# A change to a kernel

A Trainium2 kernel in raw Bass. Each change is traced through the code before it is run; then its result is given, and at the end why.

## The inputs

From the reference program:

~~~python
kernel_name = 'mk_adj_preln_d1_adj_512_30dd0a'
_drawn_inputs = setup_inputs
def setup_inputs(seed: int = 0):
    np.random.seed(seed)
    _w = jnp.asarray
    def _rec_inputs():
        import jax
        import jax.numpy as jnp
        _gk = jax.random.key(seed)
        x = -0.0002928 + 1 * jax.random.normal(jax.random.fold_in(_gk, 1), (16, 1024, 512), jnp.float32)
        _a = jax.random.bernoulli(jax.random.fold_in(_gk, 2), 0.03125, (1024, 1024))
        _af = _a.astype(jnp.float32)
        adj = _af
        return x, adj
    x, adj = _rec_inputs()
    def _L0_gnn_setup():
        import jax, jax.numpy as jnp
        import numpy as np
        B, N, D, H = (4, 2048, 512, 8)
        HD = D // H
        key = jax.random.key(seed)
        ks = jax.random.split(key, 10)
        x = jax.random.normal(ks[0], (B, N, D), dtype=jnp.float32)
        adj = (jax.random.uniform(ks[1], (N, N)) < 0.1).astype(jnp.float32)
        s = 1.0 / np.sqrt(D)
        Wq = jax.random.normal(ks[2], (D, D), dtype=jnp.float32) * s
        Wk = jax.random.normal(ks[3], (D, D), dtype=jnp.float32) * s
        Wv = jax.random.normal(ks[4], (D, D), dtype=jnp.float32) * s
        Wo = jax.random.normal(ks[5], (D, D), dtype=jnp.float32) * s
        bq = jnp.zeros((D,), jnp.float32)
        bk = jnp.zeros((D,), jnp.float32)
        bv = jnp.zeros((D,), jnp.float32)
        bo = jnp.zeros((D,), jnp.float32)
        return {'x': x, 'adj': adj, 'Wq': Wq, 'bq': bq, 'Wk': Wk, 'bk': bk, 'Wv': Wv, 'bv': bv, 'Wo': Wo, 'bo': bo}
    _L0_gnn_all = _L0_gnn_setup()
    _L0_gnn_in = {k: v for k, v in _L0_gnn_all.items() if k in ('Wq', 'bq', 'Wk', 'bk', 'Wv', 'bv', 'Wo', 'bo', )}
    del _L0_gnn_all
    return {
        "x": x,
        "adj": adj,
        "L0_gnn_Wq": _L0_gnn_in["Wq"],
        "L0_gnn_bq": _L0_gnn_in["bq"],
        "L0_gnn_Wk": _L0_gnn_in["Wk"],
        "L0_gnn_bk": _L0_gnn_in["bk"],
        "L0_gnn_Wv": _L0_gnn_in["Wv"],
        "L0_gnn_bv": _L0_gnn_in["bv"],
        "L0_gnn_Wo": _L0_gnn_in["Wo"],
        "L0_gnn_bo": _L0_gnn_in["bo"],
    }
def setup_inputs(seed=0):
    import zlib
    import numpy as np
    out = dict(_drawn_inputs(seed))
    spreads = {'L0_gnn_bq': (0.0, 0.8),
     'L0_gnn_bk': (0.0, 0.8),
     'L0_gnn_bv': (0.0, 0.1),
     'L0_gnn_bo': (0.0, 0.1)}
    factors = {}
    for name, (base, spread) in spreads.items():
        noise = np.random.default_rng([zlib.crc32(name.encode()), seed]).standard_normal(out[name].shape)
        drawn = base * np.exp(spread * noise) if base else spread * noise
        out[name] = jnp.asarray(drawn.astype(out[name].dtype))
    for name, factor in factors.items():
        out[name] = (out[name] * factor).astype(out[name].dtype)
    return out
~~~

## The kernel

This version passes the check below. Parts that the changes do not touch are left out, as marked.

~~~python
from contextlib import ExitStack
import concourse.bass as bass
from concourse import mybir
ALU = mybir.AluOpType
ACT = mybir.ActivationFunctionType
F32 = mybir.dt.float32
F32R = mybir.dt.float32r
BF16 = mybir.dt.bfloat16
# ... lines 9 to 18 stand in the diff
        self.H = heads
        self.HD = self.D // heads
        self.C = self.D // P
        self.T = self.N // P
        self.PAIRS = heads // 2
        self.HALVES = self.N // BANK
        assert self.HD == 64 and self.N == 1024 and self.D == BANK and self.PAIRS == self.C
def after(eng, sem, count):
    if isinstance(count, int) and count <= 0:
        return
    eng.wait_ge(sem, count)
def wait_apart(eng, sem, count, passed):
    eng.wait_ge(sem, count)
    eng.sem_inc(passed, 1)
def halves(n=2):
    return [(h, slice(h * BANK, (h + 1) * BANK)) for h in range(n)]
def project_stage(nc, sh, ctx_outer, io, scratch, keep):
    x, adj, Wq, bq, Wk, bk, Wv, bv, Wo, bo = io
    qk_d, v_d = scratch
    mask, maskT, Wo_hi, Wo_lo, bo_bc, ident, identb = keep
    B, C, T, PAIRS = sh.B, sh.C, sh.T, sh.PAIRS
    J = 2 * PAIRS
    with ExitStack() as ctx:
        def sb(name, shape, dt):
            return ctx.enter_context(nc.sbuf_tensor(name, shape, dt))
        def sem(name):
            return ctx.enter_context(nc.semaphore(name))
# ... lines 46 to 51 stand in the diff
        lo_out = sb("lo_out", [P, 2, sh.N], F32R)
        v_out = sb("v_out", [P, PAIRS, T, P], F32)
        bv_bc = sb("bv_bc", [P, sh.D], F32)
        bqk = sb("bqk", [P, PAIRS, 2], F32)
# ... lines 56 to 64 left out
        nmr = sb("nmr", [P, T], F32)
        tp = ctx.enter_context(nc.psum_tensor("tp", [P, 2, BANK], F32))
        qk_ps = ctx.enter_context(nc.psum_tensor("qk_ps", [P, 2, sh.N], F32))
# ... lines 68 to 74 stand in the diff
        identb_made = sem("identb_made")
        bias_scaled = sem("bias_scaled")
        w_hi_made = sem("w_hi_made")
        w_lo_made = sem("w_lo_made")
        adj_turned = sem("adj_turned")
        maskT_made = sem("maskT_made")
        mask_made = sem("mask_made")
# ... lines 82 to 96 left out
        W_raw = [xs[:, 0:C, :], xs[:, C:2 * C, :], v_flat[:, 0], v_flat[:, 1]]
        W_scale = [1.0 / 8.0, 1.0, 1.0, 1.0]
        LN_OPS = 2 * T + 7
        block = ctx.enter_context(nc.Block())
        @block.sync
# ... lines 102 to 116 stand in the diff
                    sp.dma_start(xs[:, :, :], x[b + 1].rearrange("(t p) n -> p t n", p=P)).then_inc(x_loaded, 16)
                for j in range(J):
                    sp.wait_ge(qk_hi_made, b * J + (j + 1))
                    sp.dma_start(qk_d[b, j // 2, 2 * (j % 2)], hi_out[:, j % 2, :].bitcast(F32)).then_inc(qk_stored[j % 2], 16)
                    sp.wait_ge(qk_lo_made, b * J + (j + 1))
                    sp.dma_start(qk_d[b, j // 2, 2 * (j % 2) + 1], lo_out[:, j % 2, :].bitcast(F32)).then_inc(qk_stored[j % 2], 16)
                sp.wait_ge(v_made, b * T + T)
                sp.dma_start(v_d[b].rearrange("a p n -> p a n"),
# ... lines 125 to 128 left out
            for i in range(2):
                sp.wait_ge(qk_stored[i], 32 * (J // 2) * B)
            sp.wait_ge(v_stored, 16 * B)
        @block.gpsimd
        def _(pool):
# ... lines 134 to 138 left out
        def _(act):
# ... lines 140 to 142 left out
            def relu_ln(b):
# ... lines 144 to 146 left out
                for t in range(T):
                    nc.scalar.activation(xs[:, t, :], xs[:, t, :], ACT.Relu, bias=nmr[:, t:t + 1],
                                         scale=rstd[:, t:t + 1]).then_inc(h_made, 1)
# ... lines 150 to 165 left out
        def _(dve):
# ... lines 167 to 176 left out
            def layer_norm(b):
                at = b * LN_OPS
                dve.wait_ge(x_loaded, b * 16 + 16)
                for t in range(T):
                    nc.vector.bn_stats(stats[:, t, :], xs[:, t, :]).then_inc(ln_steps, 1)
                wait_apart(dve, ln_steps, at + T, stats_passed)
                for t in range(T):
                    nc.vector.bn_aggr(mv[:, t, :], stats[:, t, :]).then_inc(ln_steps, 1)
                dve.wait_ge(ln_steps, at + 2 * T)
                nc.vector.tensor_scalar(ve[:, :], mv[:, :, 1], EPS, None, ALU.add).then_inc(ln_steps, 1)
                dve.wait_ge(ln_steps, at + 2 * T + 1)
                nc.vector.reciprocal(rv[:, :], ve[:, :]).then_inc(ln_steps, 1)
                dve.wait_ge(sqrt_made, b + 1)
                nc.vector.tensor_tensor(t1[:, :], y0[:, :], y0[:, :], ALU.mult).then_inc(ln_steps, 1)
                dve.wait_ge(ln_steps, at + 2 * T + 3)
                nc.vector.tensor_tensor(t2[:, :], t1[:, :], ve[:, :], ALU.mult).then_inc(ln_steps, 1)
                dve.wait_ge(ln_steps, at + 2 * T + 4)
                nc.vector.tensor_scalar(t3[:, :], t2[:, :], -0.5, 1.5, ALU.mult, ALU.add).then_inc(ln_steps, 1)
                dve.wait_ge(ln_steps, at + 2 * T + 5)
                nc.vector.tensor_tensor(rstd[:, :], y0[:, :], t3[:, :], ALU.mult).then_inc(ln_steps, 1)
# ... lines 197 to 212 stand in the diff
                    cols = slice(t * P, (t + 1) * P)
                    nc.vector.tensor_tensor(hT_lo[:, :, cols], tp[:, t % 2, :].rearrange("p (c n) -> p c n", c=C),
                                            hT_hi[:, :, cols].bitcast(F32), ALU.subtract).then_inc(hT_lo_made, 1)
                for j in range(J):
                    dve.wait_ge(qk_hi_made, b * J + (j + 1))
                    nc.vector.scalar_tensor_tensor(out=lo_out[:, j % 2, :], in0=qk_ps[:, j % 2, :],
                                                   scalar=bqk[:, j // 2, j % 2:j % 2 + 1],
                                                   in1=hi_out[:, j % 2, :].bitcast(F32), op0=ALU.add,
                                                   op1=ALU.subtract).then_inc(qk_lo_made, 1)
                    if j == 2 and not last:
                        layer_norm(b + 1)
                after(dve, v_stored, b * 16)
                for t in range(T):
                    dve.wait_ge(v_ready, b * T + (t + 1))
                    nc.vector.tensor_tensor(v_out[:, :, t, :], v_ps[:, t % 2, :].rearrange("p (a n) -> p a n", a=PAIRS),
                                            bv_bc[:, :].rearrange("p (a n) -> p a n", a=PAIRS),
                                            ALU.add).then_inc(v_made, 1)
            first_then_loop(dve, B, step)
# ... lines 231 to 244 stand in the diff
            def three_passes(out, lhs, rhs, n):
                for c in range(n):
                    for k, (l, r) in enumerate(((0, 0), (0, 1), (1, 0))):
                        mm = pe.matmul(out, lhs(l, c), rhs(r, c), start=(c == 0 and k == 0), stop=(c == n - 1 and k == 2))
                return mm
            hT = (hT_hi, hT_lo)
            def step(b, last):
                for t in range(T):
                    pe.wait_ge(h_made, b * T + (t + 1))
                    after(pe, hT_lo_made, b * T + (t - 1))
                    for c in range(C):
                        mm = pe.transpose(tp[:, t % 2, c * P:(c + 1) * P], xs[:, t, c * P:(c + 1) * P], ident[:, :])
                    mm.then_inc(h_turned, 1)
                for j in range(J):
                    w = (W_hi[j % 2], W_lo[j % 2])
                    after(pe, qk_lo_made, b * J + (j - 1))
                    for h, cols in halves():
                        if j == 0:
                            pe.wait_ge(hT_lo_made, b * T + 4 * (h + 1))
                        mm = three_passes(qk_ps[:, j % 2, cols],
                                          lambda l, c: w[l][:, c, (j // 2) * P:(j // 2 + 1) * P],
                                          lambda r, c: hT[r][:, c, cols], C)
                    mm.then_inc(qk_ready, 1)
                for t in range(T):
                    after(pe, v_made, b * T + (t - 1))
                    mm = three_passes(v_ps[:, t % 2, :], lambda l, c: hT[l][:, c, t * P:(t + 1) * P],
                                      lambda r, c: (W_hi[2], W_lo[2])[r][:, c, :], C)
                    mm.then_inc(v_ready, 1)
            first_then_loop(pe, B, step)
def first_then_loop(eng, count, step):
    step(0, False)
# ... lines 276 to 291 stand in the diff
        def sem(name):
            return ctx.enter_context(nc.semaphore(name))
        k_hl = sb("k_hl", [P, 2, 2, N], F32R)
        q_hh = sb("q_hh", [P, 2, 2, N], F32R)
        k_h1 = sb("k_h1", [P, 2, 2, N], F32R)
        q_lm = sb("q_lm", [P, 2, 2, N], F32R)
        v_sb = sb("v_sb", [P, 2, T, P], F32)
# ... lines 299 to 315 stand in the diff
        qk2_loaded = [sem(f"qk2_loaded{i}") for i in range(2)]
        v_loaded = [sem(f"v_loaded{i}") for i in range(2)]
        x_loaded = [sem(f"x2_loaded{i}") for i in range(RING)]
# ... lines 319 to 333 stand in the diff
        added = sem("added")
        sum_ready = sem("sum_ready")
        log_taken = sem("log_taken")
        recip_ready = sem("recip_ready")
        o_normed = sem("o_normed")
        oT_hi_made = sem("oT_hi_made")
        oT_lo_made = sem("oT_lo_made")
        y_ready = sem("y_ready")
# ... lines 342 to 358 stand in the diff
                for dst, rows, s in ((q_hh, lo, QHI), (k_hl, lo, KHI), (q_hh, hi, QHI), (k_hl, hi, KLO)):
# ... lines 360 to 394 stand in the diff
            nc.gpsimd.memset(pieces[:, :, :, :], 0.0).then_inc(consts, 1)
            nc.gpsimd.memset(ones[:, :], 1.0).then_inc(consts, 1)
            pool.wait_ge(consts, 2)
            nc.gpsimd.memset(k_h1[HD:P, :, :, :].bitcast(F32), 1.0).then_inc(consts, 1)
            nc.gpsimd.memset(q_lm[HD:P, :, :, :].bitcast(F32), 0.0).then_inc(q_lm_zeroed, 1)
            pool.wait_ge(q_lm_zeroed, 1)
            def low_part(n, pair):
                pool.wait_ge(oT_hi_made, n + 1)
                nc.gpsimd.tensor_tensor(oT_lo[:, pair, :], o_sb[:, :], oT_hi[:, pair, :].bitcast(F32),
                                        ALU.subtract).then_inc(oT_lo_made, 1)
            def add_bo(b, i):
# ... lines 406 to 441 stand in the diff
            def copy_o(n):
                act.wait_ge(pv_done, n * T + T)
# ... lines 444 to 590 stand in the diff
                    for hd in range(2):
# ... lines 592 to 670 stand in the diff
            sb("bo_bc", [P, sh.D], F32),
            sb("ident", [P, P], F32),
            sb("identb", [P, P], BF16),
        )
        qk_d = nc.dram_tensor("qk_scratch", [sh.B, sh.PAIRS, 4, P, sh.N], F32).ap()
        v_d = nc.dram_tensor("v_scratch", [sh.B, sh.PAIRS, P, sh.T * P], F32).ap()
        io = (x, adj, Wq, bq, Wk, bk, Wv, bv, Wo, bo)
# ... lines 678 to 680 left out
def kernel(**inputs):
# ... lines 682 to 687 left out
    for name in _INS:
        a = _np.ascontiguousarray(inputs[name])
        arrays[f"in_{name}"] = a
        args.append(nc.dram_tensor(f"in_{name}", a.shape, _mybir.dt.from_np(a.dtype), kind="ExternalInput").ap())
# ... lines 692 to 695 left out
~~~

## The check

Each version is built for the chip and then run in the instruction-level simulator with its race detector on. The run must end, and the outputs must be finite and agree with the reference within bounds. A version can fail by a data race, a semaphore race, a deadlock, NaN or inf, wrong values, a read of memory that it has not written, or a refusal by the build. The simulator fills memory that was never written with NaN and refuses most reads of bytes that still belong to an earlier tile.

## Change 1, to the kernel above

~~~diff
--- before.py
+++ after.py
@@ -9,10 +9,12 @@
 P = 128
 EPS = 1e-5
 NEG = 1e9
+BIG = 2.0 ** 30
 BANK = 512
 MX_OF_STEP = [0, 0, 3, 3, 3, 3, 4, 0]
 MROW_A_STEP, MROW_B_STEP = 5, 7
-OUT_OF_STEP = [0, 0, 0, 2, 2, 1, 2, 1]
+TILES_OF_STEP = [[], [], [], [0, 1], [2, 3], [4], [5, 6], [7]]
+TILES_AFTER_MROW_A = [4, 5, 6, 7]
 class Shapes:
     def __init__(self, x, heads):
         self.B, self.N, self.D = x.shape
@@ -46,6 +48,7 @@
         W_hi = [sb(f"w{n}_hi", [P, C, sh.D], F32R) for n in "qkv"] + [Wo_hi]
         W_lo = [sb(f"w{n}_lo", [P, C, sh.D], F32R) for n in "qkv"] + [Wo_lo]
         xs = sb("xs", [P, T, sh.D], F32)
+        adj_sb = sb("adj_sb", [P, 2, sh.N], F32)
         hT_hi = sb("hT_hi", [P, C, sh.N], F32R)
         hT_lo = sb("hT_lo", [P, C, sh.N], F32R)
         hi_out = sb("hi_out", [P, 2, sh.N], F32R)
@@ -68,7 +71,7 @@
         v_ps = ctx.enter_context(nc.psum_tensor("v_ps", [P, 2, BANK], F32))
         w_loaded = [sem(f"w_loaded{i}") for i in range(4)]
         bias_loaded = sem("bias_loaded")
-        adj_loaded = sem("adj_loaded")
+        adj_loaded = [sem(f"adj_loaded{i}") for i in range(2)]
         x_loaded = sem("x_loaded")
         zeroed = sem("zeroed")
         ident_made = sem("ident_made")
@@ -102,15 +105,18 @@
         def _(sp):
             for i, w in enumerate((Wq, Wk, Wv, Wo)):
                 sp.dma_start(W_raw[i], w.rearrange("(c p) n -> p c n", p=P)).then_inc(w_loaded[i], 16)
-                if i == 1:
-                    sp.dma_start(mask[:, :, :], adj.rearrange("(t p) n -> p t n", p=P)).then_inc(adj_loaded, 16)
             with nc.allow_non_contiguous_dma(reason="two vectors of 512, once"):
                 sp.dma_start(bqk[:, :, 0], bq.rearrange("(c p) -> p c", p=P)).then_inc(bias_loaded, 16)
                 sp.dma_start(bqk[:, :, 1], bk.rearrange("(c p) -> p c", p=P)).then_inc(bias_loaded, 16)
             sp.dma_start(bv_bc[:, :], bv.rearrange("(a n) -> a n", a=1).partition_broadcast(P)).then_inc(bias_loaded, 16)
             sp.dma_start(bo_bc[:, :], bo.rearrange("(a n) -> a n", a=1).partition_broadcast(P)).then_inc(bias_loaded, 16)
-            sp.wait_ge(w_lo_made, 2)
-            sp.dma_start(xs[:, :, :], x[0].rearrange("(t p) n -> p t n", p=P)).then_inc(x_loaded, 16)
+            for t in range(T):
+                if t == 2:
+                    sp.wait_ge(w_lo_made, 2)
+                    sp.dma_start(xs[:, :, :], x[0].rearrange("(t p) n -> p t n", p=P)).then_inc(x_loaded, 16)
+                after(sp, maskT_made, 2 * (t - 1))
+                after(sp, mask_made, t - 1)
+                sp.dma_start(adj_sb[:, t % 2, :], adj[t * P:(t + 1) * P, :]).then_inc(adj_loaded[t % 2], 16)
             def step(b, last):
                 if not last:
                     sp.wait_ge(h_turned, b * T + T)
@@ -197,16 +203,16 @@
                 dve.wait_ge(ln_steps, at + 2 * T + 6)
                 nc.vector.scalar_tensor_tensor(out=nmr[:, :], in0=mv[:, :, 0], scalar=-1.0, in1=rstd[:, :],
                                                op0=ALU.mult, op1=ALU.mult).then_inc(ln_steps, 1)
-            layer_norm(0)
             for t in range(T):
-                for h, cols in halves():
-                    g = 2 * t + h
-                    dve.wait_ge(adj_turned, g + 1)
-                    nc.vector.tensor_scalar(maskT[:, t, cols], v_ps[:, g % 2, :], -1.0, None,
+                for h in range(2):
+                    dve.wait_ge(adj_turned, 2 * t + h + 1)
+                    nc.vector.tensor_scalar(maskT[:, 4 * h:4 * h + 4, t * P:(t + 1) * P],
+                                            v_ps[:, h, :].rearrange("p (k n) -> p k n", k=4), -1.0, None,
                                             ALU.add).then_inc(maskT_made, 1)
-            for t in range(T):
-                nc.vector.tensor_scalar(mask[:, t, :], mask[:, t, :], -1.0, NEG, ALU.add,
+                nc.vector.tensor_scalar(mask[:, t, :], adj_sb[:, t % 2, :], -1.0, BIG, ALU.add,
                                         ALU.mult).then_inc(mask_made, 1)
+                if t == 1:
+                    layer_norm(0)
             def step(b, last):
                 for t in range(T):
                     dve.wait_ge(hT_hi_made, b * T + (t + 1))
@@ -231,14 +237,13 @@
         @block.tensor
         def _(pe):
             pe.wait_ge(ident_made, 1)
-            pe.wait_ge(adj_loaded, 16)
             for t in range(T):
+                pe.wait_ge(adj_loaded[t % 2], 16 * (t // 2 + 1))
                 for h in range(2):
-                    g = 2 * t + h
-                    after(pe, maskT_made, g - 1)
+                    after(pe, maskT_made, 2 * (t - 1) + h + 1)
                     for i in range(4):
-                        qt = 4 * h + i
-                        mm = pe.transpose(v_ps[:, g % 2, i * P:(i + 1) * P], mask[:, qt, t * P:(t + 1) * P], ident[:, :])
+                        kt = 4 * h + i
+                        mm = pe.transpose(v_ps[:, h, i * P:(i + 1) * P], adj_sb[:, t % 2, kt * P:(kt + 1) * P], ident[:, :])
                     mm.then_inc(adj_turned, 1)
             pe.wait_ge(w_lo_made, 4)
             pe.wait_ge(maskT_made, 2 * T)
@@ -276,16 +281,57 @@
     with eng.Fori(1, count - 1) as b:
         step(b, False)
     step(count - 1, True)
+def weave(base, more):
+    out, done = [], 0
+    for i, item in enumerate(base):
+        out.append(item)
+        upto = len(more) * (i + 1) // len(base)
+        out += more[done:upto]
+        done = upto
+    return out
+def slot_order(T, behind, ahead, outs):
+    items = []
+    j = 0
+    for s in range(T):
+        pairs = [[("st", s, hd), ("exp", s, hd)] + ([("acc", s, hd)] if s else []) for hd in range(2)]
+        w = [("w", s, h) for h in range(2)] if s or behind else []
+        mx = []
+        for _ in range(MX_OF_STEP[s] if ahead else 0):
+            mx.append([("mx", j)] + ([("split", j // T)] if j % T == T - 1 else []))
+            j += 1
+        base = pairs[0] + sum(mx[:1], []) + pairs[1] + w[:1] + sum(mx[1:2], []) + w[1:] + sum(mx[2:], [])
+        if behind and s == 0:
+            base += [("copy_o",)]
+        if behind and s == 1:
+            base += [("sum",), ("recip",)]
+        if behind and s == 2:
+            base += [("norm",), ("high",)]
+        if behind and s == 3:
+            base = [("low",)] + base
+        if ahead and s == MROW_A_STEP:
+            items += pairs[0] + [("mrow", 0), ("keep", 0)]
+            base = base[len(pairs[0]):]
+        more = [("out", i, c) for i in (TILES_OF_STEP[s] if outs else []) for c in range(4)]
+        if more:
+            base = weave(base, more)
+            for i in TILES_OF_STEP[s]:
+                base.insert(base.index(("out", i, 0)), ("bo", i))
+                base.insert(base.index(("out", i, 3)) + 1, ("add", i))
+        if ahead and s == MROW_B_STEP:
+            base += [("mrow", 1), ("keep", 1)]
+        items += base
+    return items
 def attend_stage(nc, sh, io, scratch, keep, out):
     x = io[0]
     qk_d, v_d = scratch
     mask, maskT, Wo_hi, Wo_lo, bo_bc, ident, identb = keep
     B, N, D, T, PAIRS, HD = sh.B, sh.N, sh.D, sh.T, sh.PAIRS, sh.HD
-    U = 2 * T
+    HT = 2 * T
     MROWS = 3
     KB_ROWS = HD + MROWS
     ADDS = 2 * (T - 1)
-    RING = 2
+    RING = 4
+    NS = B * PAIRS
     with ExitStack() as ctx:
         def sb(name, shape, dt):
             return ctx.enter_context(nc.sbuf_tensor(name, shape, dt))
@@ -299,17 +345,18 @@
         probs = sb("probs", [P, 2, 2, N], F32)
         acc = sb("acc", [P, 2, N], F32)
         o_sb = sb("o_sb", [P, N], F32)
+        rsum = sb("rsum", [P, N], F32)
         oT_hi = sb("oT_hi", [P, PAIRS, N], F32R)
         oT_lo = sb("oT_lo", [P, PAIRS, N], F32R)
         xy = sb("xy", [P, RING, D], F32)
         ones = sb("ones", [P, HD], F32)
         qmax = sb("qmax", [P, 2, T], F32)
+        empty = sb("empty", [P, 2, T], F32)
         rest = sb("rest", [P, 2, T], F32)
         pieces = sb("pieces", [P, 2, T, KB_ROWS + 1], BF16)
         def pb(name, cols):
             return ctx.enter_context(nc.psum_tensor(name, [P, cols], F32))
-        mx_ps = pb("mx_ps", N)
-        st_ps = pb("st_ps", N)
+        sc_ps = [pb(f"sc_ps{i}", N) for i in range(2)]
         o_ps = pb("o_ps", N)
         misc = pb("misc", N)
         qk_loaded = [sem(f"qk_loaded{i}") for i in range(2)]
@@ -319,15 +366,13 @@
         y_stored = [sem(f"y_stored{i}") for i in range(RING)]
         consts = sem("consts")
         q_lm_zeroed = sem("q_lm_zeroed")
-        mx_ready = sem("mx_ready")
-        mx_taken = sem("mx_taken")
+        sc_ready = sem("sc_ready")
+        sc_read = sem("sc_read")
         mx_passed = sem("mx_passed")
         stores_passed = sem("stores_passed")
         m_steps = sem("m_steps")
         mrow_ready = sem("mrow_ready")
         mrow_kept = sem("mrow_kept")
-        st_ready = sem("st_ready")
-        st_masked = sem("st_masked")
         exp_done = sem("exp_done")
         pv_done = sem("pv_done")
         o_copied = sem("o_copied")
@@ -342,17 +387,35 @@
         xbo_made = sem("xbo_made")
         y_made = sem("y_made")
         block = ctx.enter_context(nc.Block())
-        NS = B * PAIRS
-        LOOP = 4
-        before = [sum(MX_OF_STEP[:s]) for s in range(T)]
-        outs_before = [sum(OUT_OF_STEP[:s]) for s in range(T)]
-        def is_last(n):
-            return isinstance(n, int) and n == NS - 1
-        def is_first(n):
-            return isinstance(n, int) and n == 0
+        orders = {
+            "first": slot_order(T, False, True, False),
+            "outs": slot_order(T, True, True, True),
+            "plain": slot_order(T, True, True, False),
+            "last": slot_order(T, True, False, False),
+        }
+        def kind_of(n, p):
+            if isinstance(n, int) and n in (0, NS - 1):
+                return "first" if n == 0 else "last"
+            return "outs" if p == 0 else "plain"
+        def items_of(n, p):
+            k = 0
+            for item in orders[kind_of(n, p)]:
+                yield item, k
+                k += item[0] in ("st", "mx")
+        def unit_of(n, p, item):
+            return next(k for i, k in items_of(n, p) if i == item)
+        UNITS = 2 * HT
+        LEAD = HT
+        def every_slot(eng, slot):
+            slot(0, 0, 0, 0)
+            with eng.Fori(0, B - 1) as b:
+                for i in range(1, PAIRS + 1):
+                    slot(b * PAIRS + i, i % PAIRS, b * 2 + i // 2, b)
+            for n in range(NS - 3, NS):
+                slot(n, n % PAIRS, n // 2, B - 1)
         @block.sync
         def _(sp):
-            def load(b, pair, par, n, v_too=True):
+            def load(b, pair, par, n):
                 src = lambda i: qk_d[b, pair, i].rearrange("(h p) n -> p h n", h=2)
                 lo, hi = slice(0, HD), slice(HD, P)
                 QHI, QLO, KHI, KLO = range(4)
@@ -360,35 +423,35 @@
                     sp.dma_start(dst[rows, par].bitcast(F32), src(s)).then_inc(qk_loaded[par], 16)
                 for dst, s in ((k_h1, KHI), (q_lm, QLO)):
                     sp.dma_start(dst[lo, par].bitcast(F32), src(s)).then_inc(qk2_loaded[par], 16)
-                if v_too:
-                    after(sp, pv_done, n * T - T)
-                    sp.dma_start(v_sb[:, par].rearrange("p t n -> p (t n)"), v_d[b, pair]).then_inc(v_loaded[par], 16)
+                after(sp, pv_done, n * T - T)
+                sp.dma_start(v_sb[:, par].rearrange("p t n -> p (t n)"), v_d[b, pair]).then_inc(v_loaded[par], 16)
+            def load_x(b, i):
+                sp.dma_start(xy[:, i % RING, :], x[b, i * P:(i + 1) * P, :]).then_inc(x_loaded[i % RING], 16)
             def outs(b):
-                for i in range(T + RING):
-                    if i < T:
-                        if i >= RING:
-                            sp.wait_ge(y_made, b * T + (i - RING + 1))
-                            sp.dma_start(out[b, (i - RING) * P:(i - RING + 1) * P, :], xy[:, i % RING, :]).then_inc(y_stored[i % RING], 16)
-                            sp.wait_ge(y_stored[i % RING], b * (16 * T // RING) + 16 * (i // RING))
-                        sp.dma_start(xy[:, i % RING, :], x[b, i * P:(i + 1) * P, :]).then_inc(x_loaded[i % RING], 16)
-                    else:
-                        sp.wait_ge(y_made, b * T + (i - RING + 1))
-                        sp.dma_start(out[b, (i - RING) * P:(i - RING + 1) * P, :], xy[:, i % RING, :]).then_inc(y_stored[i % RING], 16)
+                for i in range(RING):
+                    load_x(b, i)
+                for i in range(T):
+                    sp.wait_ge(y_made, b * T + (i + 1))
+                    sp.dma_start(out[b, i * P:(i + 1) * P, :], xy[:, i % RING, :]).then_inc(y_stored[i % RING], 16)
+                    if i >= 1 and i - 1 + RING < T:
+                        sp.wait_ge(y_stored[(i - 1) % RING], b * (16 * T // RING) + 16 * ((i - 1) // RING + 1))
+                        load_x(b, i - 1 + RING)
                 for i in range(RING):
                     wait_apart(sp, y_stored[i], (b + 1) * (16 * T // RING), stores_passed)
             load(0, 0, 0, 0)
-            def slot(n, p, b_next, b_prev):
-                if not is_last(n):
-                    after(sp, st_ready, n * U)
-                    load(b_next, (p + 1) % PAIRS, (p + 1) % 2, n + 1)
-                if p == 0 and not is_first(n):
-                    outs(b_prev)
-            slot(0, 0, 0, 0)
-            with sp.Fori(0, B - 1) as b:
-                for i in range(1, LOOP + 1):
-                    slot(b * PAIRS + i, i % PAIRS, b if i < 3 else b + 1, b)
-            for n in range(NS - 3, NS):
-                slot(n, n % PAIRS, B - 1, B - 1)
+            def slot(n, p, half, b):
+                kind = kind_of(n, p)
+                if kind != "last":
+                    if kind != "first":
+                        sp.wait_ge(sc_ready, n * UNITS + LEAD)
+                    load(next_batch(n, p, b), (p + 1) % PAIRS, (p + 1) % 2, n + 1)
+                if kind == "outs":
+                    outs(b)
+            def next_batch(n, p, b):
+                if isinstance(n, int):
+                    return (n + 1) // PAIRS
+                return b + 1 if p in (0, PAIRS - 1) else b
+            every_slot(sp, slot)
             outs(B - 1)
         @block.gpsimd
         def _(pool):
@@ -406,36 +469,29 @@
                 pool.wait_ge(x_loaded[i % RING], b * (16 * T // RING) + 16 * (i // RING + 1))
                 nc.gpsimd.tensor_tensor(xy[:, i % RING, :], xy[:, i % RING, :], bo_bc[:, :],
                                         ALU.add).then_inc(xbo_made, 1)
-            def slot(n, p, b_prev):
-                for t in range(1, T):
-                    if p == 0 and not is_first(n):
-                        for i in range(outs_before[t], outs_before[t] + OUT_OF_STEP[t]):
-                            add_bo(b_prev, i)
-                    for hd in range(2):
-                        pool.wait_ge(exp_done, n * U + (2 * t + hd + 1))
+            def slot(n, p, half, b):
+                for item, _ in items_of(n, p):
+                    if item[0] == "acc":
+                        _, t, hd = item
+                        pool.wait_ge(exp_done, n * HT + (2 * t + hd + 1))
                         if t == 1:
                             after(pool, sum_ready, n)
-                            ins = (probs[:, 0, hd, :], probs[:, 1, hd, :])
+                            first = probs[:, 0, hd, :]
                         else:
                             pool.wait_ge(added, n * ADDS + (2 * (t - 2) + hd + 1))
-                            ins = (acc[:, hd, :], probs[:, t % 2, hd, :])
-                        nc.gpsimd.tensor_tensor(acc[:, hd, :], ins[0], ins[1], ALU.add).then_inc(added, 1)
-                    if t == 3 and not is_first(n):
+                            first = acc[:, hd, :]
+                        nc.gpsimd.tensor_tensor(acc[:, hd, :], first, probs[:, t % 2, hd, :], ALU.add).then_inc(added, 1)
+                    if item[0] == "low":
                         low_part(n - 1, (p - 1) % PAIRS)
-            slot(0, 0, 0)
-            with pool.Fori(0, B - 1) as b:
-                for i in range(1, LOOP + 1):
-                    slot(b * PAIRS + i, i % PAIRS, b)
-            for n in range(NS - 3, NS):
-                slot(n, n % PAIRS, B - 1)
+                    if item[0] == "bo":
+                        add_bo(b, item[1])
+            every_slot(pool, slot)
             low_part(NS - 1, PAIRS - 1)
             for i in range(T):
                 add_bo(B - 1, i)
         @block.scalar
         def _(act):
-            def exp(n, s, hd):
-                act.wait_ge(st_masked, n * U + (2 * s + hd + 1))
-                nc.scalar.activation(probs[:, s % 2, hd, :], probs[:, s % 2, hd, :], ACT.Exp).then_inc(exp_done, 1)
+            nc.scalar.preload_act_table_set("natural_log_exp_and_others")
             def keep_mrows(n, par, hd):
                 act.wait_ge(mrow_ready, n * 2 + (hd + 1))
                 nc.scalar.copy(q_lm[HD:KB_ROWS, par, hd, :], misc[HD:KB_ROWS, :]).then_inc(mrow_kept, 1)
@@ -444,147 +500,136 @@
                 nc.scalar.copy(o_sb[:, :], o_ps[:, :]).then_inc(o_copied, 1)
             def recip(n):
                 act.wait_ge(sum_ready, n + 1)
-                nc.scalar.activation(misc[:, :], misc[:, :], ACT.Ln).then_inc(log_taken, 1)
+                nc.scalar.activation(rsum[:, :], misc[:, :], ACT.Ln).then_inc(log_taken, 1)
                 act.wait_ge(log_taken, n + 1)
-                nc.scalar.activation(misc[:, :], misc[:, :], ACT.Exp, scale=-1.0).then_inc(recip_ready, 1)
+                nc.scalar.activation(rsum[:, :], rsum[:, :], ACT.Exp, scale=-1.0).then_inc(recip_ready, 1)
             def high_part(n, pair):
                 act.wait_ge(o_normed, n + 1)
                 nc.scalar.copy(oT_hi[:, pair, :], o_sb[:, :]).then_inc(oT_hi_made, 1)
-            def slot(n, p, b_prev):
-                for s in range(T):
-                    exp(n, s, 0)
-                    if s == MROW_B_STEP and not is_last(n):
-                        keep_mrows(n + 1, (p + 1) % 2, 1)
-                    exp(n, s, 1)
-                    if not is_first(n):
-                        if s == 0:
-                            copy_o(n - 1)
-                        if s == 1:
-                            recip(n - 1)
-                        if s == 2:
-                            high_part(n - 1, (p - 1) % PAIRS)
-                    if s == MROW_A_STEP and not is_last(n):
-                        keep_mrows(n + 1, (p + 1) % 2, 0)
+            def slot(n, p, half, b):
+                for item, k in items_of(n, p):
+                    if item[0] == "exp":
+                        _, s, hd = item
+                        act.wait_ge(sc_read, n * UNITS + (LEAD + unit_of(n, p, ("st", s, hd)) + 1))
+                        pr = probs[:, s % 2, hd, :]
+                        nc.scalar.activation(pr, pr, ACT.Exp).then_inc(exp_done, 1)
+                    if item[0] == "copy_o":
+                        copy_o(n - 1)
+                    if item[0] == "recip":
+                        recip(n - 1)
+                    if item[0] == "high":
+                        high_part(n - 1, (p - 1) % PAIRS)
+                    if item[0] == "keep":
+                        keep_mrows(n + 1, (p + 1) % 2, item[1])
             act.wait_ge(q_lm_zeroed, 1)
             keep_mrows(0, 0, 0)
             keep_mrows(0, 0, 1)
-            slot(0, 0, 0)
-            with act.Fori(0, B - 1) as b:
-                for i in range(1, LOOP + 1):
-                    slot(b * PAIRS + i, i % PAIRS, b)
-            for n in range(NS - 3, NS):
-                slot(n, n % PAIRS, B - 1)
+            every_slot(act, slot)
             copy_o(NS - 1)
             recip(NS - 1)
             high_part(NS - 1, PAIRS - 1)
         @block.vector
         def _(dve):
-            def mask_scores(n, s, hd):
-                dve.wait_ge(st_ready, n * U + (2 * s + hd + 1))
+            def mask_scores(n, s, hd, k):
+                dve.wait_ge(sc_ready, n * UNITS + (LEAD + k + 1))
                 after(dve, pv_done, n * T + (s - 1))
-                t = s - 2 if s >= 2 else T + s - 2
-                t = max(t, 1)
+                t = max(s - 2, 1) if s >= 2 else T + s - 2
                 after(dve, added, n * ADDS + (2 * (t - 1) + hd + 1 - (ADDS if s < 2 else 0)))
                 nc.vector.scalar_tensor_tensor(out=probs[:, s % 2, hd, :], in0=maskT[:, s, :], scalar=NEG,
-                                               in1=st_ps[:, :], op0=ALU.mult, op1=ALU.add).then_inc(st_masked, 1)
-            def take_max(n, j):
-                wait_apart(dve, mx_ready, n * U + (j + 1), mx_passed)
-                nc.vector.tensor_tensor_reduce(mx_ps[:, :], mx_ps[:, :], mask[:, j % T, :], 1.0, -3.0e38, ALU.add,
-                                               ALU.max, qmax[:, j // T, j % T:j % T + 1]).then_inc(mx_taken, 1)
-            def split_max(n, hd):
+                                               in1=sc_ps[k % 2][:, :], op0=ALU.mult, op1=ALU.add).then_inc(sc_read, 1)
+            def take_max(at, j, place):
+                wait_apart(dve, sc_ready, at + 1, mx_passed)
+                ps = sc_ps[place][:, :]
+                nc.vector.tensor_tensor_reduce(ps, ps, mask[:, j % T, :], 1.0, -3.0e38, ALU.add, ALU.max,
+                                               qmax[:, j // T, j % T:j % T + 1]).then_inc(sc_read, 1)
+            def split_max(n, hd, at):
                 piece = [pieces[:, hd, :, HD + i] for i in range(MROWS)]
-                at = n * 8 + 4 * hd
-                dve.wait_ge(mx_taken, n * U + T * (hd + 1))
+                q, e = qmax[:, hd, :], empty[:, hd, :]
+                done = n * 12 + 6 * hd
+                dve.wait_ge(sc_read, at)
+                nc.vector.tensor_scalar(e, q, -BIG / 2, BIG - NEG, ALU.is_lt, ALU.mult).then_inc(m_steps, 1)
+                dve.wait_ge(m_steps, done + 1)
+                nc.vector.tensor_tensor(q, q, e, ALU.add).then_inc(m_steps, 1)
+                dve.wait_ge(m_steps, done + 2)
                 after(dve, mrow_ready, n * 2 + (hd - 1))
-                nc.vector.tensor_scalar(piece[0], qmax[:, hd, :], -1.0, None, ALU.mult).then_inc(m_steps, 1)
-                dve.wait_ge(m_steps, at + 1)
-                nc.vector.scalar_tensor_tensor(out=rest[:, hd, :], in0=qmax[:, hd, :], scalar=-1.0, in1=piece[0],
+                nc.vector.tensor_scalar(piece[0], q, -1.0, None, ALU.mult).then_inc(m_steps, 1)
+                dve.wait_ge(m_steps, done + 3)
+                nc.vector.scalar_tensor_tensor(out=rest[:, hd, :], in0=q, scalar=-1.0, in1=piece[0],
                                                op0=ALU.mult, op1=ALU.subtract).then_inc(m_steps, 1)
-                dve.wait_ge(m_steps, at + 2)
+                dve.wait_ge(m_steps, done + 4)
                 nc.vector.tensor_copy(piece[1], rest[:, hd, :]).then_inc(m_steps, 1)
-                dve.wait_ge(m_steps, at + 3)
+                dve.wait_ge(m_steps, done + 5)
                 nc.vector.tensor_tensor(piece[2], rest[:, hd, :], piece[1], ALU.subtract).then_inc(m_steps, 1)
             def norm(n):
                 dve.wait_ge(recip_ready, n + 1)
-                nc.vector.tensor_tensor(o_sb[:, :], o_sb[:, :], misc[:, :], ALU.mult).then_inc(o_normed, 1)
+                nc.vector.tensor_tensor(o_sb[:, :], o_sb[:, :], rsum[:, :], ALU.mult).then_inc(o_normed, 1)
             def add_out(b, i):
                 dve.wait_ge(y_ready, b * T + (i + 1))
                 dve.wait_ge(xbo_made, b * T + (i + 1))
                 nc.vector.tensor_tensor(xy[:, i % RING, :], misc[:, (i % 2) * BANK:(i % 2 + 1) * BANK],
                                         xy[:, i % RING, :], ALU.add).then_inc(y_made, 1)
-            def slot(n, p, b_prev):
-                for s in range(T):
-                    mask_scores(n, s, 0)
-                    js = [] if is_last(n) else list(range(before[s], before[s] + MX_OF_STEP[s]))
-                    for j in js[:1]:
-                        take_max(n + 1, j)
-                    mask_scores(n, s, 1)
-                    for j in js[1:]:
-                        take_max(n + 1, j)
-                        if j == T:
-                            split_max(n + 1, 0)
-                    if js and js[-1] == U - 1:
-                        split_max(n + 1, 1)
-                    if s == 2 and not is_first(n):
+            def slot(n, p, half, b):
+                for item, k in items_of(n, p):
+                    if item[0] == "st":
+                        mask_scores(n, item[1], item[2], k)
+                    if item[0] == "mx":
+                        take_max(n * UNITS + (LEAD + k), item[1], k % 2)
+                    if item[0] == "split":
+                        split_max(n + 1, item[1], n * UNITS + (LEAD + k))
+                    if item[0] == "norm":
                         norm(n - 1)
-                    if p == 0 and not is_first(n):
-                        for i in range(outs_before[s], outs_before[s] + OUT_OF_STEP[s]):
-                            add_out(b_prev, i)
+                    if item[0] == "add":
+                        add_out(b, item[1])
             dve.wait_ge(consts, 1)
-            for j in range(U):
-                take_max(0, j)
+            for j in range(HT):
+                take_max(j, j, j % 2)
                 if j % T == T - 1:
-                    split_max(0, j // T)
-            slot(0, 0, 0)
-            with dve.Fori(0, B - 1) as b:
-                for i in range(1, LOOP + 1):
-                    slot(b * PAIRS + i, i % PAIRS, b)
-            for n in range(NS - 3, NS):
-                slot(n, n % PAIRS, B - 1)
+                    split_max(0, j // T, j + 1)
+            every_slot(dve, slot)
             norm(NS - 1)
             for i in range(T):
                 add_out(B - 1, i)
         @block.tensor
         def _(pe):
-            def query_scores(n, j, par, loads):
+            def query_scores(at, j, place, par):
                 hd, qt = j // T, j % T
-                if j == 0:
-                    pe.wait_ge(qk_loaded[par], loads * 64)
-                after(pe, mx_taken, n * U + j)
+                after(pe, sc_read, at - 1)
                 for h, cols in halves():
-                    mm = pe.matmul(mx_ps[:, cols], q_hh[:, par, hd, qt * P:(qt + 1) * P], k_hl[:, par, hd, cols],
-                                   start=True, stop=True)
-                mm.then_inc(mx_ready, 1)
+                    mm = pe.matmul(sc_ps[place][:, cols], q_hh[:, par, hd, qt * P:(qt + 1) * P],
+                                   k_hl[:, par, hd, cols], start=True, stop=True)
+                mm.then_inc(sc_ready, 1)
             def max_rows(n, hd):
-                pe.wait_ge(m_steps, n * 8 + 4 * (hd + 1))
+                pe.wait_ge(m_steps, n * 12 + 6 * (hd + 1))
                 for qt in range(T):
                     mm = pe.matmul(misc[0:KB_ROWS, qt * P:(qt + 1) * P], pieces[:, hd, qt, 0:KB_ROWS], identb[:, :],
                                    start=True, stop=True)
                 mm.then_inc(mrow_ready, 1)
-            def key_scores(n, s, hd, par, loads):
+            def key_scores(n, s, hd, par, loads, k):
                 if s == 0:
                     pe.wait_ge(mrow_kept, n * 2 + (hd + 1))
                     if hd == 0:
                         pe.wait_ge(qk2_loaded[par], loads * 32)
-                after(pe, st_masked, n * U + (2 * s + hd))
+                after(pe, sc_read, n * UNITS + (LEAD + k - 1))
                 keys = slice(s * P, (s + 1) * P)
+                ps = sc_ps[k % 2]
                 for h, cols in halves():
-                    pe.matmul(st_ps[:, cols], k_hl[:, par, hd, keys], q_hh[:, par, hd, cols], start=True, stop=False)
+                    pe.matmul(ps[:, cols], k_hl[:, par, hd, keys], q_hh[:, par, hd, cols], start=True, stop=False)
                 for h, cols in halves():
-                    mm = pe.matmul(st_ps[:, cols], k_h1[:, par, hd, keys], q_lm[:, par, hd, cols],
-                                   start=False, stop=True)
-                mm.then_inc(st_ready, 1)
-            def weigh(n, s, par, loads):
-                if s == 0:
+                    mm = pe.matmul(ps[:, cols], k_h1[:, par, hd, keys], q_lm[:, par, hd, cols], start=False, stop=True)
+                mm.then_inc(sc_ready, 1)
+            def weigh(n, s, h, par, loads):
+                if s == 0 and h == 0:
                     pe.wait_ge(v_loaded[par], loads * 16)
                     after(pe, o_copied, n)
-                pe.wait_ge(exp_done, n * U + (2 * s + 2))
-                for h, cols in halves():
-                    for hd in range(2):
-                        rows = slice(hd * HD, (hd + 1) * HD)
-                        mm = pe.matmul(o_ps[rows, cols], v_sb[:, par, s, rows], probs[:, s % 2, hd, cols],
-                                       start=(s == 0), stop=(s == T - 1))
-                mm.then_inc(pv_done, 1)
+                if h == 0:
+                    pe.wait_ge(exp_done, n * HT + (2 * s + 2))
+                cols = slice(h * BANK, (h + 1) * BANK)
+                for hd in range(2):
+                    rows = slice(hd * HD, (hd + 1) * HD)
+                    mm = pe.matmul(o_ps[rows, cols], v_sb[:, par, s, rows], probs[:, s % 2, hd, cols],
+                                   start=(s == 0), stop=(s == T - 1))
+                if h == 1:
+                    mm.then_inc(pv_done, 1)
             def sums(n):
                 pe.wait_ge(added, n * ADDS + ADDS)
                 for h, cols in halves():
@@ -592,79 +637,76 @@
                         rows = slice(hd * HD, (hd + 1) * HD)
                         mm = pe.matmul(misc[rows, cols], ones[:, :], acc[:, hd, cols], start=True, stop=True)
                 mm.then_inc(sum_ready, 1)
-            def project_out(b, i):
+            def project_out(b, i, c):
                 toks = slice(i * P, (i + 1) * P)
                 o = misc[:, (i % 2) * BANK:(i % 2 + 1) * BANK]
-                if i == 0:
+                if i == 0 and c == 0:
                     pe.wait_ge(oT_lo_made, b * PAIRS + PAIRS)
-                if i >= 2:
+                if i >= 2 and c == 0:
                     pe.wait_ge(y_made, b * T + (i - 1))
-                for c in range(PAIRS):
-                    for k, (l, r) in enumerate(((oT_hi, Wo_hi), (oT_hi, Wo_lo), (oT_lo, Wo_hi))):
-                        mm = pe.matmul(o, l[:, c, toks], r[:, c, :], start=(c == 0 and k == 0),
-                                       stop=(c == PAIRS - 1 and k == 2))
-                mm.then_inc(y_ready, 1)
-            def slot(n, p, half, b_prev):
-                par = p % 2
-                nxt = (p + 1) % 2
+                for k, (l, r) in enumerate(((oT_hi, Wo_hi), (oT_hi, Wo_lo), (oT_lo, Wo_hi))):
+                    mm = pe.matmul(o, l[:, c, toks], r[:, c, :], start=(c == 0 and k == 0),
+                                   stop=(c == PAIRS - 1 and k == 2))
+                if c == PAIRS - 1:
+                    mm.then_inc(y_ready, 1)
+            def slot(n, p, half, b):
+                par, nxt = p % 2, (p + 1) % 2
                 loads = half + 1
-                loads_next = loads + 1 if par == 1 else loads
-                prev_loads = loads if par == 1 else half
-                outs = p == 0 and not is_first(n)
-                for s in range(T):
-                    js = [] if is_last(n) else list(range(before[s], before[s] + MX_OF_STEP[s]))
-                    key_scores(n, s, 0, par, loads)
-                    for j in js[:1]:
-                        query_scores(n + 1, j, nxt, loads_next)
-                    key_scores(n, s, 1, par, loads)
-                    for j in js[1:2]:
-                        query_scores(n + 1, j, nxt, loads_next)
-                    if s == 0:
-                        if not is_first(n):
-                            weigh(n - 1, T - 1, nxt, prev_loads)
-                    else:
-                        weigh(n, s - 1, par, loads)
-                    for j in js[2:]:
-                        query_scores(n + 1, j, nxt, loads_next)
-                    if s == 1 and not is_first(n):
+                loads_next = loads + par
+                loads_prev = half + par
+                tiles = 0
+                for item, k in items_of(n, p):
+                    if item[0] == "st":
+                        key_scores(n, item[1], item[2], par, loads, k)
+                    if item[0] == "mx":
+                        if item[1] == 0:
+                            pe.wait_ge(qk_loaded[nxt], loads_next * 64)
+                        query_scores(n * UNITS + (LEAD + k), item[1], k % 2, nxt)
+                    if item[0] == "w":
+                        _, s, h = item
+                        if s == 0:
+                            weigh(n - 1, T - 1, h, nxt, loads_prev)
+                        else:
+                            weigh(n, s - 1, h, par, loads)
+                    if item[0] == "sum":
                         sums(n - 1)
-                    if outs and OUT_OF_STEP[s]:
-                        pe.wait_ge(o_normed, n)
-                        if s > MROW_A_STEP:
+                    if item[0] == "mrow":
+                        after(pe, log_taken, n)
+                        if item[1] == 1:
                             pe.wait_ge(mrow_kept, n * 2 + 3)
-                        for i in range(outs_before[s], outs_before[s] + OUT_OF_STEP[s]):
-                            project_out(b_prev, i)
-                    if not is_last(n) and s in (MROW_A_STEP, MROW_B_STEP):
-                        after(pe, o_normed, n)
-                        if s == MROW_B_STEP:
-                            pe.wait_ge(mrow_kept, n * 2 + 3)
-                        if outs:
-                            pe.wait_ge(y_made, b_prev * T + outs_before[s] + OUT_OF_STEP[s])
-                        max_rows(n + 1, 0 if s == MROW_A_STEP else 1)
-            for j in range(U):
-                query_scores(0, j, 0, 1)
+                        if tiles:
+                            pe.wait_ge(y_made, b * T + tiles)
+                        max_rows(n + 1, item[1])
+                    if item[0] == "out":
+                        _, i, c = item
+                        if c == 0:
+                            pe.wait_ge(log_taken, n)
+                            if i in TILES_AFTER_MROW_A:
+                                pe.wait_ge(mrow_kept, n * 2 + 3)
+                        project_out(b, i, c)
+                        tiles = i + 1
+            pe.wait_ge(qk_loaded[0], 64)
+            for j in range(HT):
+                query_scores(j, j, j % 2, 0)
             pe.wait_ge(consts, 3)
             max_rows(0, 0)
             pe.wait_ge(mrow_kept, 1)
             max_rows(0, 1)
-            slot(0, 0, 0, 0)
-            with pe.Fori(0, B - 1) as b:
-                for i in range(1, LOOP + 1):
-                    slot(b * PAIRS + i, i % PAIRS, b * 2 + i // 2, b)
-            for n in range(NS - 3, NS):
-                slot(n, n % PAIRS, n // 2, B - 1)
-            weigh(NS - 1, T - 1, 1, NS // 2)
+            every_slot(pe, slot)
+            for h in range(2):
+                weigh(NS - 1, T - 1, h, 1, NS // 2)
             sums(NS - 1)
-            pe.wait_ge(o_normed, NS)
+            pe.wait_ge(log_taken, NS)
             for i in range(T):
-                project_out(B - 1, i)
+                for c in range(PAIRS):
+                    project_out(B - 1, i, c)
 def graph_attention_kernel(nc, x, adj, Wq, bq, Wk, bk, Wv, bv, Wo, bo, out):
     sh = Shapes(x, heads=8)
     with ExitStack() as ctx:
         def sb(name, shape, dt):
             return ctx.enter_context(nc.sbuf_tensor(name, shape, dt))
         keep = (
-            sb("mask", [P, sh.T, sh.N], F32),
+            sb("mask", [P, sh.T, sh.N], BF16),
             sb("maskT", [P, sh.T, sh.N], BF16),
             sb("Wo_hi", [P, sh.C, sh.D], F32R),
             sb("Wo_lo", [P, sh.C, sh.D], F32R),
~~~

### Trace

1. Hunks in order.
- Constants: `BIG = 2.0 ** 30`, `TILES_OF_STEP`, `TILES_AFTER_MROW_A`.
- Stage one: new `adj_sb` (2 x 4 KiB per partition), `adj_loaded` becomes a pair, adjacency streamed by row tile, x load moved inside that loop, `layer_norm(0)` moved after tile 1, transposes read `adj_sb` into `v_ps[:, h]`.
- `weave` and `slot_order`: one item list shared by all engines.
- Stage two: `RING` 4, `rsum`, `empty`, `sc_ps` pair for `mx_ps`/`st_ps`, `sc_ready`/`sc_read` for four semaphores.
- SP, Pool, ACT, DVE and PE slots rewritten over the list; a table preload added.
- `mask` becomes BF16.

2. Space. `mask` falls from 32 KiB to 16 KiB per partition. Stage one adds 8 KiB; stage two adds 4 KiB (`rsum`), 4 KiB (`xy`) and 64 bytes (`empty`). Both stages shrink. Stage-two PSUM: two `sc_ps` of two banks, `o_ps` two, `misc` two, which is exactly eight.

3. Is an `adj_sb` half overwritten early? Tile t waits `maskT_made >= 2*(t-1)` and `mask_made >= t-1`. At t=2 that is 2 and 1: both transposed halves and the mask of tile 0 are done. At t=7 it is 12 and 6, tile 5. PE waits `adj_loaded[t % 2]` at `16*(t//2+1)`: 16, 16, 32, ..., 64. Each half has one DMA in flight, so a partial count cannot satisfy the wait.

4. Does moving `layer_norm(0)` deadlock? DVE finishes tiles 0 and 1, whose loads precede the x load, then waits `x_loaded`. SP at t=2 needs `maskT_made` 2 only after issuing x. The x load waits `w_lo_made >= 2`; its producer is left out, but the earlier code also reached `layer_norm(0)` only after that count. No cycle appears.

5. Transpose layout. Block kt=4h+i of row tile t lands in `v_ps[:, h, i*P...]`, as keys by queries. DVE writes `maskT[:, 4*h:4*h+4, t*P:(t+1)*P]`, the same matrix as before. Bank h is rewritten after `maskT_made >= 2*(t-1)+h+1`: at t=1, h=0 that is 1. It holds through t=7, h=1, where it is 14.

6. Unit counting. `MX_OF_STEP` sums to 16, so a slot has 16 st and 16 mx units, and the prelude has 16. Slot n starts at 32n+16, an even number, so `k % 2` keeps alternating across slots. A unit at index u waits `sc_read >= u-1`, meaning unit u-2 of the same place was read. DVE alone increments `sc_read` and PE alone `sc_ready`, each in list order. `items_of` yields k before counting, so `split` sees the count including its last mx. That matches `sc_read >= at`.

7. Probability buffers. `mask_scores` for s=4 waits `pv_done >= 8n+3` (weigh of s=2) and `added` for t=2. For s=0 it waits 8n-1 and `added` of t=6 in the previous slot; slot 0 gives nonpositive counts and skips. `exp` waits the `sc_read` of its own st unit. The split `weigh` increments only at h=1, so neither half can be overtaken.

8. Does `misc` collide? Users are `sums`, tiles and `max_rows`. `sums(n-1)` at step 1 follows `key_scores(n, 0, 1)`, which waited `mrow_kept >= 2n+2`. Tiles wait `log_taken >= n`, after the Ln read. The first row matmul, at step 5, has `tiles = 4` and waits `y_made >= 8b+4`. Tile 4 onwards waits `mrow_kept >= 2n+3`. The second, at the end of step 7, waits that count and `y_made >= 8b+8`. A tile reuses its bank after `y_made >= 8b+i-1`. PSUM collisions in a bank, which the Trainium skill's PSUM page says raise an error for any two engines, are closed here.

9. Accumulations interleaved. `weave` places out matmuls between weigh and score matmuls, but each group owns other banks. The two heads in `o_ps` write rows 0-63 and 64-127, separate quadrants. The PSUM page puts `first_mm` clearing per bank and quadrant, so no partial sum is lost.

10. `rsum` and `o_sb`. Ln now writes `rsum`; the former `norm` read ended before `high_part`, which waited `o_normed`. `copy_o(n-1)` overwrites `o_sb` after `exp` of slot n, which depends on `added` t=6 of slot n-1, after `low` on Pool. Each Q7 core works in order, so a completed later add covers the earlier subtraction.

11. Loads. SP waits `sc_ready >= 32n+16`, so all scores of slot n-1 are done before their buffers refill; V waits `pv_done >= 8n`. Load counts: n=5 gives half 2, par 1, next 4 (slot 6, even buffer's fourth load), previous 3 (slot 4, third). Both agree. `next_batch` gives b+1 for p=3 and p=0, as slots 4b+4 and 4b+5 need.

12. The x ring. Load of tile m follows `y_stored` of tile m-4, reached once tile m-3 is made. Pool's bias add for tile 7 in step 7 needs tile 4, made in step 5; tile 4 in step 5 needs tile 1, from step 3. No wait points forward. Counts are 32 per batch and ring place, and the batch ends with all four places waited.

13. Cross-engine deadlock. At step 5 ACT's `keep` waits for PE's `mrow`, which waits for DVE's add of tile 3, then Pool's bias add 3, all earlier in the shared list. `low` waits on `high` of step 2. The `sum` at step 1 releases Pool's first add. All edges point backwards.

14. Numbers. -2^30 is exact in BF16, whereas -1e9 would not be. An empty row's maximum rounds to -2^30; `empty` adds 73741824, exact in fp32, giving -1e9 to match `maskT * NEG`. `split_max` now has six increments, matching 12 and 6 in PE's wait. `empty`, `rest` and `pieces` are each rewritten behind waits.

15. Builder question: `preload_act_table_set` is a new call whose signature is not shown; the named set exists and, by the ScalarE page, holds both exp and ln. This remains the main unseen risk.

16. Weighing: no fault was found. The riskiest access is the reuse of the shared `sc_ps` by both kinds of score, closed by `after(pe, sc_read, n * UNITS + (LEAD + k - 1))`. The forecast is a pass.

Verdict before the run: it passes the check (chance of passing: 85 in 100).

### Result

The version passed the check.

## Why change 1 passed

A near version deadlocked:

~~~text
DeadlockException: Deadlock detected!
simulate(): machine quiescent with 6 timeline(s) still parked — deadlock:
  Core 0: ACT waits for DVE, DVE waits for PE, PE waits for ACT.
  The program has branches, so an instruction said to be still to come may never run.
  Core 0: ACT is stuck at I-3351 (Activation, kernel.py:514): sc_read (Sem149) is 164 and must be >= 166. DVE I-3747 (TensorScalarPtr, kernel.py:537) adds 1 on each pass of its loop, and DVE is stuck in that loop at I-4767; 207 more instructions would add to it.
[cut]
~~~

From that version to this one:

~~~diff
--- before.py
+++ after.py
@@ -310,5 +310,6 @@
             base = [("low",)] + base
         if ahead and s == MROW_A_STEP:
-            base = pairs[0] + [("mrow", 0)] + base[len(pairs[0]):] + [("keep", 0)]
+            items += pairs[0] + [("mrow", 0), ("keep", 0)]
+            base = base[len(pairs[0]):]
         more = [("out", i, c) for i in (TILES_OF_STEP[s] if outs else []) for c in range(4)]
         if more:
~~~

The place that could most easily have broken is step 5 of an "outs" slot. PE may not start tile 4 until head 0's row maxima have left `misc`: `if i in TILES_AFTER_MROW_A: pe.wait_ge(mrow_kept, n * 2 + 3)`. ACT supplies that count at `("keep", 0)`, in list order. `items += pairs[0] + [("mrow", 0), ("keep", 0)]` puts the copy before `weave` and before the second head's `exp`. The eight remaining items are woven with four chunks, so `("out", 4, 0)` follows the second `st`.

In the near version `keep` closed a base of 13 items. `weave` put the first chunk after the fourth item, `mrow`. PE then waited for `keep`; ACT stood before it at `("exp", 5, 1)`; that needed DVE to read scores that PE had not issued.

The message fits slot 4, the first "outs" slot. Its base is 4*32+16 = 144, and the second `st` of step 5 is unit 21, so `exp` needs 166. Units 0 to 19 were read, giving 164. The cycle ACT, DVE, PE is the printed one; PE's stuck instruction is cut, but between units 19 and 20 PE's list holds only `mrow` and `("out", 4, 0)`, and their one unmet wait on ACT is that on `mrow_kept`. The deciding rule comes from the code: each compute engine issues its share of one list in order.

On a chip. No chip run of this version is shown, and a pass in the simulator leaves that open.

The trace in hindsight. The pass was reached without the decisive placement. Step 8 quotes tile 4's wait on `mrow_kept >= 2n+3`, and step 13 follows `keep` only back to `mrow` and tile 3; neither checks that `keep` precedes the second `exp` and `("out", 4, 0)`.

Step 13 is false in "All edges point backwards": Pool's `("acc", 1, 0)` waits `after(pool, sum_ready, n)`, while `("sum",)` is appended at the end of step 1. That forward edge is harmless, because PE's intervening items need no step-1 add. Step 1 overstates the list: SP's `slot` never calls `items_of`, so only Pool, ACT, DVE and PE walk it.

The other counts recompute correctly. Step 15 rested on an unseen signature, and step 4 on a left-out producer; the result settles both for the simulator.

To carry over. When several engines walk one interleaved item list, place every wait in it and check that the item that increments comes before any item, on its own engine, whose inputs depend on the waiter. Recheck this after an interleaving helper moves items.
